# TensorE warm-up products around the second-phase routing fills, and a longer run of early row loads on the SP queue

A Trainium2 kernel in raw Bass, reviewed for correctness before it was run.

## The reference

~~~python
import numpy as np
import jax
import jax.numpy as jnp
def _softmax(x, axis=-1):
    return jax.nn.softmax(x, axis=axis)
def _gelu(x):
    return jax.nn.gelu(x, approximate=True)
def _silu(x):
    return jax.nn.silu(x)
def _sigmoid(x):
    return jax.nn.sigmoid(x)
def _layernorm(x, axis=-1, eps=1e-05):
    m = jnp.mean(x, axis=axis, keepdims=True)
    v = jnp.var(x, axis=axis, keepdims=True)
    return (x - m) / jnp.sqrt(v + eps)
def _scatter_add(tgt, idx, src, axis=0):
    return tgt.at[idx].add(src)
def _segment_sum(src, seg, n):
    return jax.ops.segment_sum(src, seg, n)
kernel_name = 'mk_flamingo_gated_d2_seqx_r8_fec106'
def setup_inputs(seed: int=0):
    np.random.seed(seed)
    _w = jnp.asarray
    def _rec_inputs():
        import jax
        import jax.numpy as jnp
        _rk = jax.random.key(seed)
        x = 0.5 + 0.2887 * jax.random.normal(jax.random.fold_in(_rk, 1), (4, 256, 256), jnp.float32)
        _lenS = 256 - jax.random.randint(jax.random.fold_in(_rk, 7), (4,), 0, max(1, 256 // 4) + 1, jnp.int32)
        _lenS2 = 256 - jax.random.randint(jax.random.fold_in(_rk, 8), (4,), 0, max(1, 256 // 4) + 1, jnp.int32)
        _ctx_512P = jax.random.normal(jax.random.fold_in(_rk, 11), (4, 16, 64), jnp.float32)
        _ctx_512c = jax.random.dirichlet(jax.random.fold_in(_rk, 511), 0.3 * jnp.ones((16,), jnp.float32), (4, 256))
        _ctx_512t = jnp.einsum('bsk,bkd->bsd', _ctx_512c, _ctx_512P)
        _ctx_512t = _ctx_512t * jax.lax.rsqrt(jnp.mean(jnp.square(_ctx_512t)) + 1e-12) * 0.953939
        ctx_512 = -0.000392918 + 0.999932 * (_ctx_512t + 0.3 * jax.random.normal(jax.random.fold_in(_rk, 611), (4, 256, 64), jnp.float32))
        _validS = jnp.arange(256)[None, :] < _lenS[:, None]
        _validS2 = jnp.arange(256)[None, :] < _lenS2[:, None]
        _causal = jnp.tril(jnp.ones((256, 256), dtype=bool))
        mask_SxS2_bk1 = jnp.broadcast_to(_validS2[0:1, :], (256, 256))
        mask_BxS2_bf0 = jnp.logical_not(jnp.ones((4, 256), dtype=bool))
        _g = jax.random.normal(jax.random.fold_in(_rk, 9001), (2, 2), jnp.float32)
        _g = jnp.sign(_g) * jnp.maximum(jnp.abs(_g), 1.0) + (_g == 0) * 1.0
        g_xattn = _g[0]
        g_ffn = _g[1]
        return (x, ctx_512, mask_SxS2_bk1, mask_BxS2_bf0, g_xattn, g_ffn)
    x, ctx_512, mask_SxS2_bk1, mask_BxS2_bf0, g_xattn, g_ffn = _rec_inputs()
    def _L0_xattn_setup():
        import jax, jax.numpy as jnp
        import numpy as np
        B, N, D = (16, 256, 64)
        H = 4
        TOP_K_RATIO = 0.3
        key = jax.random.key(seed)
        k1, k2, k3, k4 = jax.random.split(key, 4)
        h = jax.random.normal(k1, (B, N, D), dtype=jnp.float32)
        adj_raw = jax.random.uniform(k2, (B, N, N), dtype=jnp.float32)
        lim = 1.0 / np.sqrt(D)
        Wq = jax.random.uniform(k3, (D, D), minval=-lim, maxval=lim, dtype=jnp.float32)
        Wk = jax.random.uniform(k4, (D, D), minval=-lim, maxval=lim, dtype=jnp.float32)
        gamma_raw = jnp.float32(-0.85)
        return {'h': h, 'adj_raw': adj_raw, 'Wq': Wq, 'Wk': Wk, 'gamma_raw': gamma_raw}
    _L0_xattn_all = _L0_xattn_setup()
    _L0_xattn_in = {k: v for k, v in _L0_xattn_all.items() if k in ('Wq', 'Wk', 'gamma_raw')}
    del _L0_xattn_all
    def _L0_ffn_setup():
        import jax, jax.numpy as jnp
        import numpy as np
        NUM_EXPERTS = 4
        key = jax.random.key(seed)
        k1, k2, k3 = jax.random.split(key, 3)
        B, N, H = (8, 256, 256)
        E = NUM_EXPERTS
        I = H * 4 // E
        x = jax.random.normal(k1, (B, N, H), dtype=jnp.float32)
        gate_up_proj = jax.random.normal(k2, (E, H, 2 * I), dtype=jnp.float32) * 0.02
        down_proj = jax.random.normal(k3, (E, I, H), dtype=jnp.float32) * 0.02
        return {'x': x, 'gate_up_proj': gate_up_proj, 'down_proj': down_proj}
    _L0_ffn_all = _L0_ffn_setup()
    _L0_ffn_in = {k: v for k, v in _L0_ffn_all.items() if k in ('gate_up_proj', 'down_proj')}
    del _L0_ffn_all
    def _L1_xattn_setup():
        import jax, jax.numpy as jnp
        import numpy as np
        B, S, H = (8, 256, 64)
        key = jax.random.key(seed)
        kq, kk, kqc, kwq, kwk = jax.random.split(key, 5)
        q = jax.random.normal(kq, (B, S, H), dtype=jnp.float32)
        k = jax.random.normal(kk, (B, S, H), dtype=jnp.float32)
        qc_score = jax.random.uniform(kqc, (B, S, S), dtype=jnp.float32)
        attn_mask = jnp.triu(jnp.ones((S, S), dtype=bool), k=1)
        key_padding_mask = jnp.zeros((B, S), dtype=bool)
        scale = 1.0 / np.sqrt(H)
        Wq = jax.random.normal(kwq, (H, H), dtype=jnp.float32) * scale
        Wk = jax.random.normal(kwk, (H, H), dtype=jnp.float32) * scale
        bq = jnp.zeros((H,), dtype=jnp.float32)
        bk = jnp.zeros((H,), dtype=jnp.float32)
        return {'q': q, 'k': k, 'attn_mask': attn_mask, 'key_padding_mask': key_padding_mask, 'qc_score': qc_score, 'Wq': Wq, 'bq': bq, 'Wk': Wk, 'bk': bk}
    _L1_xattn_all = _L1_xattn_setup()
    _L1_xattn_in = {k: v for k, v in _L1_xattn_all.items() if k in ('Wq', 'bq', 'Wk', 'bk')}
    del _L1_xattn_all
    def _L1_ffn_setup():
        import jax, jax.numpy as jnp
        import numpy as np
        NUM_EXPERTS = 64
        TOP_K = 8
        HIDDEN = 256
        INTER = 96
        key = jax.random.key(seed)
        k1, k2, k3, k4, k5 = jax.random.split(key, 5)
        hidden_states = jax.random.normal(k1, (4, 32, HIDDEN), dtype=jnp.float32)
        gate_w = jax.random.normal(k2, (HIDDEN, NUM_EXPERTS), dtype=jnp.float32) * 0.02
        w_gate = jax.random.normal(k3, (NUM_EXPERTS, HIDDEN, INTER), dtype=jnp.float32) * 0.02
        w_up = jax.random.normal(k4, (NUM_EXPERTS, HIDDEN, INTER), dtype=jnp.float32) * 0.02
        w_down = jax.random.normal(k5, (NUM_EXPERTS, INTER, HIDDEN), dtype=jnp.float32) * 0.02
        return {'hidden_states': hidden_states, 'gate_w': gate_w, 'w_gate': w_gate, 'w_up': w_up, 'w_down': w_down}
    _L1_ffn_all = _L1_ffn_setup()
    _L1_ffn_in = {k: v for k, v in _L1_ffn_all.items() if k in ('gate_w', 'w_gate', 'w_up', 'w_down')}
    del _L1_ffn_all
    return {'x': x, 'ctx_512': ctx_512, 'mask_SxS2_bk1': mask_SxS2_bk1, 'mask_BxS2_bf0': mask_BxS2_bf0, 'g_xattn': g_xattn, 'g_ffn': g_ffn, 'L0_xattn_Wq': _L0_xattn_in['Wq'], 'L0_xattn_Wk': _L0_xattn_in['Wk'], 'L0_xattn_gamma_raw': _L0_xattn_in['gamma_raw'], 'L0_ffn_gate_up_proj': _L0_ffn_in['gate_up_proj'], 'L0_ffn_down_proj': _L0_ffn_in['down_proj'], 'L1_xattn_Wq': _L1_xattn_in['Wq'], 'L1_xattn_bq': _L1_xattn_in['bq'], 'L1_xattn_Wk': _L1_xattn_in['Wk'], 'L1_xattn_bk': _L1_xattn_in['bk'], 'L1_ffn_gate_w': _L1_ffn_in['gate_w'], 'L1_ffn_w_gate': _L1_ffn_in['w_gate'], 'L1_ffn_w_up': _L1_ffn_in['w_up'], 'L1_ffn_w_down': _L1_ffn_in['w_down']}
def reference(x, ctx_512, mask_SxS2_bk1, mask_BxS2_bf0, g_xattn, g_ffn, L0_xattn_Wq, L0_xattn_Wk, L0_xattn_gamma_raw, L0_ffn_gate_up_proj, L0_ffn_down_proj, L1_xattn_Wq, L1_xattn_bq, L1_xattn_Wk, L1_xattn_bk, L1_ffn_gate_w, L1_ffn_w_gate, L1_ffn_w_up, L1_ffn_w_down):
    import jax
    import jax.numpy as jnp
    def _L0_xattn_ref(h, adj_raw, Wq, Wk, gamma_raw):
        import jax, jax.numpy as jnp
        import numpy as np
        B, N, D = (16, 256, 64)
        H = 4
        TOP_K_RATIO = 0.3
        b, n, dm = h.shape
        d = dm // H
        Q = (h @ Wq.T).reshape(b, n, H, d).transpose(0, 2, 1, 3)
        K = (h @ Wk.T).reshape(b, n, H, d).transpose(0, 2, 1, 3)
        sim = jnp.einsum('bhnd,bhmd->bnm', Q, K) / (jnp.sqrt(jnp.float32(d)) * H)
        k = max(1, int(n * TOP_K_RATIO))
        topk_vals = jax.lax.top_k(sim, k)[0]
        threshold = topk_vals[:, :, -1:]
        sparse_mask = (sim >= threshold).astype(sim.dtype)
        A_learned = jax.nn.sigmoid(sim) * sparse_mask
        A_learned = (A_learned + jnp.swapaxes(A_learned, -1, -2)) * 0.5
        gamma = jax.nn.sigmoid(gamma_raw)
        return (1.0 - gamma) * adj_raw + gamma * A_learned
    def _L0_ffn_ref(x, gate_up_proj, down_proj):
        import jax, jax.numpy as jnp
        import numpy as np
        NUM_EXPERTS = 4
        B, N, H = x.shape
        E, _, two_I = gate_up_proj.shape
        I = two_I // 2
        G = N // E
        x4 = x.reshape(B, G, E, H)
        gu = jnp.einsum('bgeh,ehd->bged', x4, gate_up_proj)
        gate, up = (gu[..., :I], gu[..., I:])
        inter = jax.nn.silu(gate) * up
        out = jnp.einsum('bgei,eih->bgeh', inter, down_proj)
        return out.reshape(B, N, H)
    def _L1_xattn_ref(q, k, attn_mask, key_padding_mask, qc_score, Wq, bq, Wk, bk):
        import jax, jax.numpy as jnp
        import numpy as np
        B, S, H = (8, 256, 64)
        qp = jnp.einsum('bsh,oh->bso', q, Wq) + bq
        kp = jnp.einsum('bth,oh->bto', k, Wk) + bk
        scaling = jnp.asarray(float(H) ** (-0.5), dtype=qp.dtype)
        scores = jnp.einsum('bsh,bth->bst', qp, kp) * scaling
        scores = scores * qc_score
        mask = attn_mask[None, :, :] | key_padding_mask[:, None, :]
        scores = jnp.where(mask, -jnp.inf, scores)
        return jax.nn.softmax(scores, axis=-1)
    def _L1_ffn_ref(hidden_states, gate_w, w_gate, w_up, w_down):
        import jax, jax.numpy as jnp
        import numpy as np
        NUM_EXPERTS = 64
        TOP_K = 8
        HIDDEN = 256
        INTER = 96
        orig_shape = hidden_states.shape
        x = hidden_states.reshape(-1, orig_shape[-1])
        T = x.shape[0]
        router_logits = x @ gate_w
        probs = jax.nn.softmax(router_logits.astype(jnp.float32), axis=-1)
        top_vals, top_idx = jax.lax.top_k(probs, TOP_K)
        top_vals = top_vals / jnp.sum(top_vals, axis=-1, keepdims=True)
        rw = jnp.zeros((T, NUM_EXPERTS), dtype=x.dtype)
        rw = rw.at[jnp.arange(T)[:, None], top_idx].set(top_vals)
        g = jnp.einsum('th,ehi->tei', x, w_gate)
        u = jnp.einsum('th,ehi->tei', x, w_up)
        h = jax.nn.silu(g) * u
        h = h * rw[:, :, None]
        out = jnp.einsum('tei,eih->th', h, w_down)
        return out.reshape(orig_shape)
    x = x + jnp.tanh(g_xattn[0]) * _L0_xattn_ref(ctx_512, _layernorm(x, axis=-1), L0_xattn_Wq, L0_xattn_Wk, L0_xattn_gamma_raw)
    x = x + jnp.tanh(g_ffn[0]) * _L0_ffn_ref(_layernorm(x, axis=-1), L0_ffn_gate_up_proj, L0_ffn_down_proj)
    x = x + jnp.tanh(g_xattn[1]) * _L1_xattn_ref(ctx_512, ctx_512, mask_SxS2_bk1, mask_BxS2_bf0, _layernorm(x, axis=-1), L1_xattn_Wq, L1_xattn_bq, L1_xattn_Wk, L1_xattn_bk)
    x = x + jnp.tanh(g_ffn[1]) * _L1_ffn_ref(_layernorm(x, axis=-1), L1_ffn_gate_w, L1_ffn_w_gate, L1_ffn_w_up, L1_ffn_w_down)
    return x
_drawn_inputs = setup_inputs
def setup_inputs(seed=0):
    import zlib
    import numpy as np
    out = dict(_drawn_inputs(seed))
    spreads = {'g_ffn': (-1.0, 0.6), 'L1_xattn_bq': (0.0, 0.8), 'L1_xattn_bk': (0.0, 0.8)}
    factors = {'L0_ffn_gate_up_proj': 4.312,
     'L0_ffn_down_proj': 4.308,
     'L1_xattn_Wq': 3.083,
     'L1_xattn_Wk': 3.114,
     'L1_ffn_gate_w': 8.0,
     'L1_ffn_w_gate': 8.0,
     'L1_ffn_w_up': 8.0,
     'L1_ffn_w_down': 8.0}
    for name, (base, spread) in spreads.items():
        noise = np.random.default_rng([zlib.crc32(name.encode()), seed]).standard_normal(out[name].shape)
        drawn = base * np.exp(spread * noise) if base else spread * noise
        out[name] = jnp.asarray(drawn.astype(out[name].dtype))
    for name, factor in factors.items():
        out[name] = (out[name] * factor).astype(out[name].dtype)
    return out
~~~

## The kernel before

This version passed the check below.

Parts that the change does not touch are left out, as marked.

~~~python
from contextlib import ExitStack
import concourse.bass as bass
from concourse import mybir
F32 = mybir.dt.float32
U8 = mybir.dt.uint8
BF16 = mybir.dt.bfloat16
F16 = mybir.dt.float16
I32 = mybir.dt.int32
U32 = mybir.dt.uint32
ALU = mybir.AluOpType
ACT = mybir.ActivationFunctionType
P = 128
EPS = 1e-5
TOP_K_RATIO = 0.3
HEADS0 = 4
TOP_K_EXPERTS = 8
MASKED = -1e35
FLOOR = -1e30
REMOVED = -3e38
N_BANKS = 8
BANK = 512
PHASES = 2
CAP = 96
W_RING = 21
X_RING = 8
X_FIRST = 12
Y_RING = 8
G_RING = 8
OVER_AFTER = 30
TOTAL_AT = 20
SCATTERS_BACK = 3
LIST_FROM = 1
LIST_AT = 8
PAIRS_FROM = 11
LAST_AT = PAIRS_FROM + 3
SUM_FROM = 74
PAIR_FACTOR = 683
PAIR_SHIFT = 11
def gated_layers_kernel(nc, x, ctx_in, mask_ss, mask_bs, g_xattn, g_ffn, wq0, wk0, gamma_raw, gate_up, down,
                        wq1, bq1, wk1, bk1, router_w, w_gate_up, w_down, out):
    B, S, D = x.shape
    C = ctx_in.shape[2]
    NT = B * S // P
    HB = S // P
    NE0, _, GU = gate_up.shape
    I0 = GU // 2
    KC = D // P
    IC = I0 // P
    T = B * S
    NE, I1 = 2 * w_down.shape[0], w_down.shape[1]
    HALF = T // 2
    TE = HALF // NE0
    TOPK = max(1, int(S * TOP_K_RATIO))
    ROUNDS = -(-TOPK // 8)
    SIM_SCALE = 1.0 / (float(C // HEADS0) ** 0.5 * HEADS0)
    SCORE_SCALE = float(C) ** -0.5
    x_f = x.rearrange("b s d -> (b s) d").rearrange("(t p) d -> p t d", p=P)
    out_f = out.rearrange("b s d -> (b s) d").rearrange("(t p) d -> p t d", p=P)
    ctx_f = ctx_in.rearrange("b s d -> (b s) d").rearrange("(t p) d -> p t d", p=P)
    NR = PHASES * NE
    REGION = -(-(T // PHASES) // CAP) * CAP
    NP = NE // 2
    PAIRS = PHASES * NP
    UNITS = 2 * PAIRS
    HT = NT // PHASES
    MAX_OVER = T * TOP_K_EXPERTS // CAP + 1
    def pair_of_experts(p):
        return NP - 1 - p if p < NP else p - NP
    PAIR_ROWS, OVER_ROWS = 2 * CAP, 2 * (REGION - CAP)
    Y_OVER = (-(-(T * TOP_K_EXPERTS) // CAP // 2) * 2 + 2) * CAP
    SPARE = Y_OVER
    X_B = SPARE + PAIR_ROWS
    Y_A = X_B + NP * PAIR_ROWS
    X_OVER = Y_A + NP * PAIR_ROWS
    ROWS = X_OVER + PAIRS * OVER_ROWS
    OVER_KEYS = PAIRS * OVER_ROWS
    def pair_row(p):
        return pair_of_experts(p) * PAIR_ROWS + (0 if p < NP else X_B)
    def y_row(p):
        return pair_of_experts(p) * PAIR_ROWS + (Y_A if p < NP else X_B)
    def w_slot(p):
        return (p if p < NP else NP - 1 - pair_of_experts(p)) % W_RING
    def w_round(p):
        return p // W_RING + 1 if p < NP else len(range(w_slot(p), NP, W_RING)) + (p - NP) // W_RING
    rows_dram = nc.dram_tensor("expert_rows", [ROWS + PAIR_ROWS, D], F32, kind="Internal").ap()
    with ExitStack() as stack:
        def sb(name, shape, dt=F32):
            return stack.enter_context(nc.sbuf_tensor(name, shape, dt))
        def sem(name):
            return stack.enter_context(nc.semaphore(name))
        ident = sb("ident", [P, P])
        xs = sb("xs", [P, NT, D])
        ctx_rows = sb("ctx_rows", [P, NT, C])
        ctx_t = sb("ctx_t", [C, T])
        w_rows = sb("w_rows", [C, 4, C])
        w_t = sb("w_t", [C, 4, C])
        bias1 = sb("bias1", [C, 2])
        proj_rows = sb("proj_t", [P, 4, T])
        proj_t = proj_rows[0:C]
        sim = sb("sim", [P, NT, S])
        work = sb("work", [P, NT, S])
        top8 = sb("top8", [P, NT, ROUNDS, 8])
        adj = sb("adj", [P, NT, S])
        scores = sb("scores", [P, NT, S])
        x3 = scores
        mask_s8 = sb("mask_s8", [P, HB, S], U8)
# ... lines 107 to 174 left out
        last_key = sb("last_key", [HT * TOP_K_EXPERTS, 1])
        pair_keys = sb("pair_keys", [1, X_FIRST, TOP_K_EXPERTS - 1])
        picks_needed = sb("picks_needed", [1, X_FIRST], I32)
        over_of = sb("over_of", [P, 8])
        over_of_i = sb("over_of_i", [P, 2], I32)
# ... lines 180 to 184 left out
        WG, WD = 2 * KC * 2 * I1, 2 * D
# ... lines 186 to 222 left out
        psum = stack.enter_context(nc.psum_tensor("psum", [P, N_BANKS, BANK], F32))
# ... lines 224 to 234 left out
        top8_ready, rest_ready = sem("top8_ready"), sem("rest_ready")
        ab_ready = sem("ab_ready")
        xn_ready = sem("xn_ready")
        h0_ready = sem("h0_ready")
        ebias_ready, exp_ready, dead_ready = sem("ebias_ready"), sem("exp_ready"), sem("dead_ready")
        l_neg_ready, e_ready, rw_ready = sem("l_neg_ready"), sem("e_ready"), sem("rw_ready")
        consts_ready, rows_ready, rows_cleared = sem("consts_ready"), sem("rows_ready"), sem("rows_cleared")
        x3_ready, x_rows_ready = sem("x3_ready"), sem("x_rows_ready")
        chosen_ready, place_ready = sem("chosen_ready"), sem("place_ready")
        placed_a = [sem(f"placed_a{k}") for k in range(TOP_K_EXPERTS)]
        picks_done = sem("picks_done")
        picks_known = sem("picks_known")
        placed_b = [sem(f"placed_b{b}") for b in range(B // 2)]
        x_landed = [sem(f"x_landed{n}") for n in range(X_RING)]
        w_landed = [sem(f"w_landed{n}") for n in range(W_RING)]
        y_landed = [sem(f"y_landed{n}") for n in range(Y_RING)]
        xt_filled, xt_copied, gu_filled = sem("xt_filled"), sem("xt_copied"), sem("gu_filled")
        silu1_ready, h_ready, y_filled, y_ready = sem("silu1_ready"), sem("h_ready"), sem("y_filled"), sem("y_ready")
        over_diag_ready, over_list_filled, over_ready = sem("over_diag_ready"), sem("over_list_filled"), sem("over_ready")
        over_x, over_w, over_landed = sem("over_x"), sem("over_w"), sem("over_landed")
        over_xt_filled, over_xt_copied, over_gu_filled = sem("over_xt_filled"), sem("over_xt_copied"), sem("over_gu_filled")
        over_silu_ready, over_h_ready = sem("over_silu_ready"), sem("over_h_ready")
        over_y_filled, over_y_ready, over_begun = sem("over_y_filled"), sem("over_y_ready"), sem("over_begun")
        gather_at_ready, summed = sem("gather_at_ready"), sem("summed")
        gather_landed = [sem(f"gather_landed{n}") for n in range(G_RING)]
        late_landed = [sem(f"late_landed{n}") for n in range(TOP_K_EXPERTS - 1 + HT)]
        pick_pairs_ready, last_turned, last_found, last_row = sem("pick_pairs_ready"), sem("last_turned"), sem("last_found"), sem("last_row")
        late_diag_ready, late_summed = sem("late_diag_ready"), sem("late_summed")
        pairs_ready, y_done = sem("pairs_ready"), sem("y_done")
        stored = sem("stored")
        fills = []
        def add_fill(name, engine):
            fills.append((name, engine))
            return len(fills) - 1
        F_CTX, F_PROJ, F_SIM, F_SCORE = {}, {}, {}, {}
        F_CTX[0] = add_fill("ctx", "act")
        F_W = add_fill("w", "dve")
        F_PROJ[0, 0], F_PROJ[1, 0] = add_fill("q0", "act"), add_fill("k0", "dve")
        F_SIM[0], F_SIM[1] = add_fill("sim", "dve"), add_fill("sim", "act")
        F_CTX[1] = add_fill("ctx", "act")
        F_PROJ[0, 1], F_PROJ[1, 1] = add_fill("q0", "act"), add_fill("k0", "act")
        F_SIM[2], F_SIM[3] = add_fill("sim", "act"), add_fill("sim", "act")
        for w in (2, 3):
            for half in range(2):
                F_PROJ[w, half] = add_fill("proj", "act")
        for b in range(B):
            F_SCORE[b] = add_fill("score", "act")
        F_ADJT, F_XNT, F_YT, F_XNT2, F_LOGIT = {}, {}, {}, {}, {}
        F_GATE, F_UP, F_DOWN = {}, {}, {}
        def add_gate_up_fills(q):
            F_GATE[q], F_UP[q] = add_fill("gate", "act"), add_fill("up", "act")
        def add_down_fill(q):
            F_DOWN[q] = add_fill("down", "act")
        for fill, name, who in ((F_ADJT, "adjt", "dve"), (F_XNT, "xnt", "act")):
            for b in (0, 1):
                fill[b] = add_fill(name, who)
        for q in range(NE0):
            if q == NE0 - 1:
                F_ADJT[2] = add_fill("adjt", "dve")
            add_gate_up_fills(q)
            if q:
                add_down_fill(q - 1)
        add_down_fill(NE0 - 1)
        F_XNT[2] = add_fill("xnt", "act")
        F_ADJT[3] = add_fill("adjt", "dve")
        F_YT[0], F_YT[1] = add_fill("yt", "dve"), add_fill("yt", "dve")
        F_XNT[3] = add_fill("xnt", "act")
        add_gate_up_fills(NE0)
        for q in range(NE0 + 1, 2 * NE0 - 1):
            add_gate_up_fills(q)
            add_down_fill(q - 1)
        F_XNT2[0], F_XNT2[1] = add_fill("xnt2", "act"), add_fill("xnt2", "act")
        add_gate_up_fills(2 * NE0 - 1)
        F_LOGIT[0], F_LOGIT[1] = add_fill("logit", "act"), add_fill("logit", "act")
        add_down_fill(2 * NE0 - 2)
        add_down_fill(2 * NE0 - 1)
        F_RANK = {}
        F_RANK[0], F_RANK[1] = add_fill("rank", "dve"), add_fill("rank", "dve")
        F_YT[2], F_YT[3] = add_fill("yt", "dve"), add_fill("yt", "dve")
        F_ORDER = [add_fill("order", "dve") for _ in range(2)]
        F_XNT2[2], F_LOGIT[2] = add_fill("xnt2", "act"), add_fill("logit", "act")
        F_XNT2[3] = add_fill("xnt2", "act")
        F_RANK[2] = add_fill("rank", "dve")
        F_LOGIT[3] = add_fill("logit", "act")
        F_RANK[3] = add_fill("rank", "dve")
        F_COUNT = add_fill("count", "dve")
        def emptied(eng, i):
            who = fills[i][1]
            n = sum(1 for f in fills[:i + 1] if f[1] == who)
            eng.wait_ge(evac[who], n)
        def bank(i):
            return psum[:, i % N_BANKS, :]
        LAYERNORMS = ((0, None), (1, 0), (1, 1), (1, 2), (1, 3), (2, 0), (2, 1), (3, 0), (3, 1), (2, 2), (2, 3), (3, 2), (3, 3))
        def layernorm_count(n, b):
            return LAYERNORMS.index((n, b)) + 1
        def tiles_of(b):
            return range(0, NT) if b is None else range(b * HB, (b + 1) * HB)
        def span(b):
            return slice(tiles_of(b).start, tiles_of(b).stop)
        def xn_t_view(k, b, permuted):
            if permuted:
                return xn_t[:, k].rearrange("p (f e b g) -> p f e b g", f=2, e=NE0, b=B // 2)[:, b // 2, :, b % 2, :]
            return xn_t[:, k, b * S:(b + 1) * S]
        def xn_bank_view(i, k, permuted):
            src = bank(i)[:, k * S:(k + 1) * S]
            return src.rearrange("p (g e) -> p e g", e=NE0) if permuted else src
        def need(eng, semaphore, n):
            if not (isinstance(n, int) and n <= 0):
                eng.wait_ge(semaphore, n)
        def load_over(eng):
            eng.wait_ge(over_ready, 1)
            return eng.value_load(over_total[0:1, 0:1], min_val=1, max_val=MAX_OVER)
        def load_over_entry(eng, n, j, most):
            return eng.value_load(over_list[0:1, n, bass.ds(j, 1)], min_val=0, max_val=most)
        OVER_XT, OVER_Y, OVER_GU = 6, 6, 7
        LATE_BANKS = (0, 1, 6, 7)
        def pick_of(n):
            phase, m = n // (HT * TOP_K_EXPERTS), n % (HT * TOP_K_EXPERTS)
            return phase * HT + m % HT, (TOP_K_EXPERTS - 1 - m // HT)
        PICKS = NT * TOP_K_EXPERTS
        def late_sem(k, t):
            return late_landed[TOP_K_EXPERTS - 1 - k + (t - HT if k == 0 else 0)]
        block = stack.enter_context(nc.Block())
        @block.sync
        def _(sp):
            sp.dma_start(ctx_rows[:], ctx_f).then_inc(ld["ctx"], 16)
            for i, w in enumerate((wq0, wk0, wq1, wk1)):
                sp.dma_start(w_rows[:, i, :], w).then_inc(ld["w"], 16)
            sp.dma_start(bias1[:, 0:1], bq1.rearrange("(c a) -> c a", a=1)).then_inc(ld["bias"], 16)
            sp.dma_start(bias1[:, 1:2], bk1.rearrange("(c a) -> c a", a=1)).then_inc(ld["bias"], 16)
            sp.dma_start(xs[:], x_f).then_inc(ld["x"], 16)
            sp.dma_start(gates[:, 0:2], g_xattn.rearrange("(a n) -> a n", a=1).to_broadcast([P, 2])).then_inc(ld["gates"], 16)
            sp.dma_start(gates[:, 2:4], g_ffn.rearrange("(a n) -> a n", a=1).to_broadcast([P, 2])).then_inc(ld["gates"], 16)
            sp.dma_start(gates[:, 4:5], gamma_raw.to_broadcast([P, 1])).then_inc(ld["gates"], 16)
            sp.dma_start(mask_s8[:], mask_ss.rearrange("(h p) m -> p h m", p=P)).then_inc(ld["ms"], 16)
            sp.dma_start(mask_b8[:].rearrange("p b s -> p (b s)"), mask_bs.rearrange("(a b) s -> a (b s)", a=1).to_broadcast([P, B * S])).then_inc(ld["mb"], 16)
            for e in range(NE0):
                sp.dma_start(gu_w[:, e], gate_up[e].rearrange("(k p) n -> p k n", p=P)).then_inc(ld["gu"], 16)
            for e in range(NE0):
                sp.dma_start(down_w[:, e], down[e].rearrange("(k p) n -> p k n", p=P)).then_inc(ld["down"], 16)
            sp.dma_start(router[:], router_w.rearrange("(k p) n -> p k n", p=P)).then_inc(ld["router"], 16)
            def load_weights(p):
                if NP <= p < NP + W_RING:
                    return
                n, e = w_slot(p), pair_of_experts(p)
                if p >= NP:
                    sp.wait_ge(y_filled, 2 * (p - W_RING) + 2)
                sp.dma_start(wgu[n].rearrange("p h k n -> p (h k n)"), w_gate_up[e].rearrange("p h n -> p (h n)")).then_inc(w_landed[n], 16)
                sp.dma_start(wd[n].rearrange("p h d -> p (h d)"), w_down[e].rearrange("p h d -> p (h d)")).then_inc(w_landed[n], 16)
            def load_first_rows(p):
                n = p % X_RING
                if p == 0:
                    sp.wait_ge(picks_done, 2)
                else:
                    if p == 1:
                        sp.wait_ge(picks_known, 1)
                    sp.wait_ge(picks_done, sp.value_load(picks_needed[0:1, p:p + 1], min_val=1, max_val=TOP_K_EXPERTS))
                    sp.sem_inc(over_begun, 1)
                if p >= X_RING:
                    sp.wait_ge(xt_filled, 2 * (p - X_RING) + 2)
                sp.dma_start(x_slots[n].rearrange("p h d -> p (h d)"),
# ... lines 396 to 435 left out
            for p in range(19, W_RING):
                load_weights(p)
            for p in range(4, X_FIRST):
                load_first_rows(p)
            for p in range(W_RING, NP):
# ... lines 441 to 464 left out
        def _(pool):
            pool.memset(ident[:], 0.0).then_inc(ident_zero, 1)
            pool.wait_ge(ident_zero, 1)
            pool.affine_select(out=ident[:], in_=ident[:], compare_op=ALU.not_equal, fill=1.0, base=0,
                               pattern=[[-1, P]], channel_multiplier=1).then_inc(ident_ready, 1)
            pool.memset(empty_rows[:], 0.0).then_inc(rows_ready, 1)
# ... lines 471 to 473 left out
            pool.memset(ones_f[:], 1.0).then_inc(consts_ready, 1)
            pool.iota(row_id[:], [[0, 1]], base=0, channel_multiplier=1, allow_small_or_imprecise_dtypes=True).then_inc(consts_ready, 1)
            pool.memset(twos_b[:], 2.0).then_inc(consts_ready, 1)
            pool.iota(over_base[:].rearrange("p (q h) -> p q h", h=2), [[OVER_ROWS // 2, PAIRS], [0, 2]], base=0, channel_multiplier=0, allow_small_or_imprecise_dtypes=True).then_inc(consts_ready, 1)
            for n in range(PHASES):
                for h in range(2):
                    pool.iota(first_row[:, n].rearrange("p (q h) -> p q h", h=2)[:, :, h], [[PAIR_ROWS, NP]], base=OVER_KEYS + 1 + h + (1 - n) * X_B,
                              channel_multiplier=0, allow_small_or_imprecise_dtypes=True).then_inc(consts_ready, 1)
                pool.iota(over_step[:, n].rearrange("p (q h) -> p q h", h=2), [[OVER_ROWS - PAIR_ROWS, NP], [0, 2]],
                          base=n * NP * OVER_ROWS - PAIR_ROWS - OVER_KEYS - (1 - n) * X_B,
                          channel_multiplier=0, allow_small_or_imprecise_dtypes=True).then_inc(consts_ready, 1)
            pool.iota(pair_keys[:], [[-PAIR_ROWS, X_FIRST], [0, TOP_K_EXPERTS - 1]], base=OVER_KEYS + 1 + (NP - 1) * PAIR_ROWS,
                      channel_multiplier=0, allow_small_or_imprecise_dtypes=True).then_inc(consts_ready, 1)
            pool.wait_ge(consts_ready, 13)
            pool.affine_select(out=before[:], in_=twos_b[:], compare_op=ALU.is_gt, fill=0.0, base=0,
# ... lines 489 to 593 left out
        def _(pe):
            def begin(i):
                if i >= N_BANKS:
                    emptied(pe, i - N_BANKS)
            pe.wait_ge(ident_ready, 1)
            def transpose_ctx(half):
                begin(F_CTX[half])
                for t in range(NT // 2):
                    last = pe.transpose(bank(F_CTX[half])[0:C, t * P:(t + 1) * P], ctx_rows[:, half * (NT // 2) + t, :], ident[:])
                last.then_inc(bank_filled, 1)
            def project(w, half):
                i = F_PROJ[w, half]
                begin(i)
                pe.matmul(bank(i)[0:C, :], w_t[:, w, :], ctx_t[:, half * HALF:(half + 1) * HALF], start=True, stop=True).then_inc(bank_filled, 1)
            def query_times_key(layer, fill, b):
                begin(fill[b])
                for h in range(HB):
                    t = b * HB + h
                    last = pe.matmul(bank(fill[b])[:, h * S:(h + 1) * S], proj_t[:, 2 * layer, t * P:(t + 1) * P],
                                     proj_t[:, 2 * layer + 1, b * S:(b + 1) * S], start=True, stop=True)
                last.then_inc(bank_filled, 1)
            pe.wait_ge(ld["ctx"], 16)
            transpose_ctx(0)
            pe.wait_ge(ld["w"], 64)
            begin(F_W)
            for i in range(4):
                last = pe.transpose(bank(F_W)[0:C, i * C:(i + 1) * C], w_rows[:, i, :], ident[0:C, 0:C])
            last.then_inc(bank_filled, 1)
            emptied(pe, F_W)
# ... lines 623 to 640 left out
            def transpose_adj(b):
                i = F_ADJT[b]
                begin(i)
                pe.wait_ge(adj_ready, HB * (b + 1))
                for h in range(HB):
                    for m in range(HB):
                        last = pe.transpose(bank(i)[:, h * S + m * P:h * S + (m + 1) * P],
                                            adj[:, b * HB + m, h * P:(h + 1) * P], ident[:])
                last.then_inc(bank_filled, 1)
            def transpose_normed(fill, rows, ready, b):
                i = fill[b]
                begin(i)
                pe.wait_ge(ready, HB * (b + 1))
                for k in range(KC):
                    for h in range(HB):
                        last = pe.transpose(bank(i)[:, k * S + h * P:k * S + (h + 1) * P],
                                            rows[:, b * HB + h, k * P:(k + 1) * P], ident[:])
                last.then_inc(bank_filled, 1)
            def expert_down0(q):
                i = F_DOWN[q]
                begin(i)
                pe.wait_ge(h0_ready, q + 1)
                for hc in range(KC):
# ... lines 664 to 667 left out
            def expert_gate_up0(q):
                half, e = q // NE0, q % NE0
                for part, fill in enumerate((F_GATE[q], F_UP[q])):
                    begin(fill)
                    for ic in range(IC):
                        for k in range(KC):
                            c = part * I0 + ic * P
                            last = pe.matmul(bank(fill)[:, ic * TE:(ic + 1) * TE], gu_w[:, e, k, c:c + P],
                                             xn_t[:, k, half * HALF + e * TE:half * HALF + (e + 1) * TE], start=k == 0, stop=k == KC - 1)
                    last.then_inc(bank_filled, 1)
            def transpose_y0(b):
                emptied(pe, F_DOWN[b // 2 * NE0 + NE0 - 1])
                i = F_YT[b]
                begin(i)
                for h in range(HB):
                    for k in range(KC):
                        t = b * HB + h
                        last = pe.transpose(bank(i)[:, h * D + k * P:h * D + (k + 1) * P],
                                            y0_t[:, k, t * P:(t + 1) * P], ident[:])
                last.then_inc(bank_filled, 1)
            def router_logits(b):
                i = F_LOGIT[b]
                emptied(pe, F_XNT2[b])
                begin(i)
                for h in range(HB):
                    t = b * HB + h
                    for k in range(KC):
                        last = pe.matmul(bank(i)[:, h * NE:(h + 1) * NE], xn_t[:, k, t * P:(t + 1) * P], router[:, k, :],
                                         start=k == 0, stop=k == KC - 1)
                last.then_inc(bank_filled, 1)
            transpose_adj(0)
            transpose_adj(1)
            transpose_normed(F_XNT, xn, xn_ready, 0)
            transpose_normed(F_XNT, xn, xn_ready, 1)
            pe.wait_ge(ld["gu"], 16 * NE0)
            pe.wait_ge(ld["down"], 16 * NE0)
            emptied(pe, F_XNT[1])
            for q in range(NE0):
                if q == NE0 - 1:
                    transpose_adj(2)
                expert_gate_up0(q)
                if q:
                    expert_down0(q - 1)
            expert_down0(NE0 - 1)
            transpose_normed(F_XNT, xn, xn_ready, 2)
            transpose_adj(3)
            transpose_y0(0)
            transpose_y0(1)
            transpose_normed(F_XNT, xn, xn_ready, 3)
            emptied(pe, F_XNT[3])
            expert_gate_up0(NE0)
            for q in range(NE0 + 1, 2 * NE0 - 1):
                expert_gate_up0(q)
                expert_down0(q - 1)
            transpose_normed(F_XNT2, x_rows, x_rows_ready, 0)
            transpose_normed(F_XNT2, x_rows, x_rows_ready, 1)
            expert_gate_up0(2 * NE0 - 1)
            pe.wait_ge(ld["router"], 16)
            router_logits(0)
            router_logits(1)
            expert_down0(2 * NE0 - 2)
            expert_down0(2 * NE0 - 1)
            def rank_rows(b):
                i = F_RANK[b]
                begin(i)
                pe.wait_ge(chosen_ready, b + 1)
                for h in range(HB):
                    t = b * HB + h
                    at = bank(i)[:, h * NE:(h + 1) * NE]
                    first = t // (NT // PHASES) * (NT // PHASES)
                    for n in range(first, t):
                        pe.matmul(at, twos_b[:], chosen[:, n, :], start=n == first, stop=False)
                    last = pe.matmul(at, before[:], chosen[:, t, :], start=t == first, stop=True)
                last.then_inc(bank_filled, 1)
            pe.wait_ge(consts_ready, 14)
            rank_rows(0)
            rank_rows(1)
            transpose_y0(2)
            transpose_y0(3)
            begin(F_ORDER[0])
            pe.wait_ge(place_ready, B // 2)
            pe.transpose(bank(F_ORDER[0])[0:HT * TOP_K_EXPERTS, 0:P], place8[:, 0:HT].rearrange("p t k -> p (t k)"), ident[:]).then_inc(bank_filled, 1)
            begin(F_ORDER[1])
            emptied(pe, F_ORDER[0])
            pe.matmul(bank(F_ORDER[1])[0:1, 0:HT * TOP_K_EXPERTS], last_key[:], ident[0:HT * TOP_K_EXPERTS, 0:HT * TOP_K_EXPERTS],
                      start=True, stop=True).then_inc(bank_filled, 1)
            transpose_normed(F_XNT2, x_rows, x_rows_ready, 2)
            router_logits(2)
            transpose_normed(F_XNT2, x_rows, x_rows_ready, 3)
            rank_rows(2)
            router_logits(3)
            rank_rows(3)
            begin(F_COUNT)
            for t in range(NT):
                phase, n = t // (NT // PHASES), t % (NT // PHASES)
                last = pe.matmul(bank(F_COUNT)[:, (1 - phase) * NE:(2 - phase) * NE], ones_b[:], chosen[:, t, :],
                                 start=n == 0, stop=n == NT // PHASES - 1)
            last.then_inc(bank_filled, 1)
            emptied(pe, F_COUNT)
            emptied(pe, F_LOGIT[B - 1])
            def transpose_slots(u):
                p, h = u // 2, u % 2
                if h == 0:
                    pe.wait_ge(x_landed[p % X_RING], 16 * (p // X_RING + 1))
                need(pe, xt_copied, u - 1)
                for k in range(KC):
                    last = pe.transpose(psum[:, h, k * CAP:(k + 1) * CAP], x_slots[p % X_RING][:, h, k * P:(k + 1) * P],
                                        ident[0:CAP, 0:CAP])
                last.then_inc(xt_filled, 1)
            def gate_up1(u):
                p, h = u // 2, u % 2
                pe.wait_ge(xt_copied, u + 1)
                if h == 0:
                    pe.wait_ge(w_landed[w_slot(p)], 32 * w_round(p))
                need(pe, h_ready, u - 1)
                for part in range(2):
                    for k in range(KC):
                        last = pe.matmul(psum[0:I1, 2 + h, part * CAP:(part + 1) * CAP], wgu[w_slot(p)][:, h, k, part * I1:(part + 1) * I1],
                                         x_slots_t[:, h, k, :], start=k == 0, stop=k == KC - 1)
                last.then_inc(gu_filled, 1)
            def down1(u):
                p, h = u // 2, u % 2
                pe.wait_ge(h_ready, u + 1)
                need(pe, y_ready, u - 1)
                pe.matmul(psum[0:CAP, 4 + h, 0:D], h1_t[:, h], wd[w_slot(p)][:, h], start=True, stop=True).then_inc(y_filled, 1)
            def list_over():
                pe.wait_ge(over_diag_ready, 1)
                pe.matmul(psum[:, OVER_GU, 0:3 * P], ones_f[:], over_diag[:].rearrange("p n j -> p (n j)"),
                          start=True, stop=True).then_inc(over_list_filled, 1)
            def turn_last_pairs():
                pe.wait_ge(pick_pairs_ready, 1)
                pe.transpose(psum[0:HT * TOP_K_EXPERTS, OVER_GU, 0:P], pick_pair[:, HT:NT].rearrange("p t k -> p (t k)"), ident[:]).then_inc(last_turned, 1)
            def last_pairs_row():
                pe.wait_ge(last_found, 1)
                n = HT * TOP_K_EXPERTS
                pe.matmul(psum[0:1, OVER_GU, 0:n], last_pair_of[:], ident[0:n, 0:n], start=True, stop=True).then_inc(last_row, 1)
            def run_over(total_over):
                with pe.Fori(0, total_over) as j:
                    pe.wait_ge(over_x, j * 16 + 16)
                    pe.wait_ge(over_y_ready, j + 1)
                    pe.sem_inc(over_begun, 1)
                    for k in range(KC):
                        last = pe.transpose(psum[:, OVER_XT, k * CAP:(k + 1) * CAP], over_x_row[:, k * P:(k + 1) * P], ident[0:CAP, 0:CAP])
                    last.then_inc(over_xt_filled, 1)
                    pe.wait_ge(over_xt_copied, j + 1)
                    pe.wait_ge(over_w, j * 32 + 32)
                    pe.sem_inc(over_begun, 1)
                    for part in range(2):
                        for k in range(KC):
                            last = pe.matmul(psum[0:I1, OVER_GU, part * CAP:(part + 1) * CAP], over_wgu[:, k, part * I1:(part + 1) * I1],
                                             over_x_t[:, k, :], start=k == 0, stop=k == KC - 1)
                    last.then_inc(over_gu_filled, 1)
                    pe.wait_ge(over_h_ready, j + 1)
                    pe.sem_inc(over_begun, 1)
                    pe.matmul(psum[0:CAP, OVER_Y, KC * CAP:KC * CAP + D], over_h, over_wd, start=True, stop=True).then_inc(over_y_filled, 1)
            transpose_slots(0)
            transpose_slots(1)
            for u in range(UNITS):
                if u == LIST_AT:
                    list_over()
                if u == LAST_AT:
                    turn_last_pairs()
                if u == LAST_AT + 4:
                    last_pairs_row()
                if u == TOTAL_AT:
                    total_over = load_over(pe)
                if u == 2 * OVER_AFTER:
                    run_over(total_over)
                gate_up1(u)
                if u:
                    down1(u - 1)
                if u + 2 < UNITS:
                    transpose_slots(u + 2)
# ... lines 841 to 850 left out
        def _(act):
# ... lines 852 to 938 left out
            for b in (0, 1):
                evacuate_xnt(F_XNT, True, b)
            for q in range(NE0):
                silu_and_up0(q)
# ... lines 943 to 946 left out
            for b in (2, 3):
                normalise(1, b)
                evacuate_xnt(F_XNT, True, b)
            exp_scores(0)
            exp_scores(1)
# ... lines 952 to 1011 left out
            def load_rows(p):
                n = p % X_RING
                if p == X_FIRST:
                    for placed in placed_a:
                        act.wait_ge(placed, 16 * HT)
# ... lines 1017 to 1022 left out
            for u in range(UNITS):
# ... lines 1024 to 1030 left out
                if u % 2:
                    if X_FIRST <= u // 2 + X_RING < PAIRS:
                        load_rows(u // 2 + X_RING)
                elif u:
# ... lines 1035 to 1039 left out
            for n in range(PICKS // 2):
                t, k = pick_of(PICKS // 2 + n)
                act.activation(late_diag[:, n], ident[:], ACT.Copy, scale=pick_w[:, t, k:k + 1]).then_inc(late_diag_ready, 1)
        @block.vector
        def _(dve):
# ... lines 1045 to 1167 left out
            def count_picks():
                farthest, later = over_of[0:1, 0:TOP_K_EXPERTS], list_scratch[0:1, 0, 0:X_FIRST * (TOP_K_EXPERTS - 1)].rearrange("p (n k) -> p n k", n=X_FIRST)
                filled(F_ORDER[1])
                dve.tensor_reduce(farthest, bank(F_ORDER[1])[0:1, 0:HT * TOP_K_EXPERTS].rearrange("p (t k) -> p k t", t=HT),
                                  mybir.AxisListType.X, ALU.max).then_inc(evac["dve"], 1)
                emptied(dve, F_ORDER[1])
                link(dve.tensor_tensor(later, farthest[:, 1:].rearrange("p (a k) -> p a k", a=1).to_broadcast([1, X_FIRST, TOP_K_EXPERTS - 1]),
                                       pair_keys[:], ALU.is_ge))
                link(dve.tensor_reduce(list_scratch[0:1, 1, 0:X_FIRST], later, mybir.AxisListType.X, ALU.add))
                dve.tensor_scalar(picks_needed[:], list_scratch[0:1, 1, 0:X_FIRST], 1.0, None, ALU.add).then_inc(picks_known, 1)
            keep_top(1)
            for b in (0, 1):
# ... lines 1180 to 1219 left out
            def list_over(step):
# ... lines 1221 to 1255 left out
                elif step == 9:
                    dve.tensor_scalar(over_diag[:, 0], ident[:], first, None, ALU.mult)
                    dve.tensor_scalar(over_diag[:, 1], ident[:], pair, None, ALU.mult)
                    dve.tensor_scalar(over_diag[:, 2], ident[:], second, None, ALU.mult).then_inc(over_diag_ready, 1)
                elif step == 12:
                    dve.wait_ge(over_list_filled, 1)
# ... lines 1262 to 1333 left out
            FIND_FROM = PAIRS_FROM + 3 * B
            FIND_STEPS = 5 * HT + 5
# ... lines 1336 to 1380 left out
_INS = ["x", "ctx_512", "mask_SxS2_bk1", "mask_BxS2_bf0", "g_xattn", "g_ffn", "L0_xattn_Wq", "L0_xattn_Wk",
        "L0_xattn_gamma_raw", "L0_ffn_gate_up_proj", "L0_ffn_down_proj", "L1_xattn_Wq", "L1_xattn_bq", "L1_xattn_Wk",
        "L1_xattn_bk", "L1_ffn_gate_w"]
def kernel(**inputs):
# ... lines 1385 to 1390 left out
    for name in _INS:
# ... lines 1392 to 1395 left out
        args.append(nc.dram_tensor(f"in_{name}", a.shape, _mybir.dt.from_np(a.dtype), kind="ExternalInput").ap())
# ... lines 1397 to 1402 left out
    for name, a in (("L1_ffn_w_gate_up", gate_up), ("L1_ffn_w_down", down)):
        a = _np.ascontiguousarray(a)
        arrays[f"in_{name}"] = a
        args.append(nc.dram_tensor(f"in_{name}", a.shape, _mybir.dt.from_np(a.dtype), kind="ExternalInput").ap())
    x = arrays["in_x"]
    out = nc.dram_tensor("out_0", x.shape, _mybir.dt.from_np(x.dtype), kind="ExternalOutput").ap()
# ... lines 1409 to 1412 left out
~~~

## The change

The change keeps TensorE's clock from falling back while it waits on routing work in the second phase. It issues throw-away identity products into a PSUM bank reserved as `F_WARM`, which no engine evacuates. It also raises `X_FIRST` from 12 to 16, so that SP loads four more pairs' rows as soon as the picks they need have been placed. Later row loads stay with ScalarE.

~~~diff
--- before.py
+++ after.py
@@ -22,9 +22,9 @@
 PHASES = 2
 CAP = 96
 W_RING = 21
 X_RING = 8
-X_FIRST = 12
+X_FIRST = 16
 Y_RING = 8
 G_RING = 8
 OVER_AFTER = 30
 TOTAL_AT = 20
@@ -311,8 +311,9 @@
         F_RANK = {}
         F_RANK[0], F_RANK[1] = add_fill("rank", "dve"), add_fill("rank", "dve")
         F_YT[2], F_YT[3] = add_fill("yt", "dve"), add_fill("yt", "dve")
         F_ORDER = [add_fill("order", "dve") for _ in range(2)]
+        F_WARM = add_fill("warm", "nobody")
         F_XNT2[2], F_LOGIT[2] = add_fill("xnt2", "act"), add_fill("logit", "act")
         F_XNT2[3] = add_fill("xnt2", "act")
         F_RANK[2] = add_fill("rank", "dve")
         F_LOGIT[3] = add_fill("logit", "act")
@@ -750,14 +751,22 @@
             begin(F_ORDER[1])
             emptied(pe, F_ORDER[0])
             pe.matmul(bank(F_ORDER[1])[0:1, 0:HT * TOP_K_EXPERTS], last_key[:], ident[0:HT * TOP_K_EXPERTS, 0:HT * TOP_K_EXPERTS],
                       start=True, stop=True).then_inc(bank_filled, 1)
+            def keep_warm(products):
+                for _ in range(products):
+                    pe.matmul(bank(F_WARM)[:, 0:P], ident[:], ident[:], start=True, stop=True)
+            begin(F_WARM)
+            keep_warm(24)
             transpose_normed(F_XNT2, x_rows, x_rows_ready, 2)
             router_logits(2)
+            keep_warm(4)
             transpose_normed(F_XNT2, x_rows, x_rows_ready, 3)
             rank_rows(2)
             router_logits(3)
+            keep_warm(4)
             rank_rows(3)
+            keep_warm(6)
             begin(F_COUNT)
             for t in range(NT):
                 phase, n = t // (NT // PHASES), t % (NT // PHASES)
                 last = pe.matmul(bank(F_COUNT)[:, (1 - phase) * NE:(2 - phase) * NE], ones_b[:], chosen[:, t, :],
~~~

## The check

The check is the build for the chip, then a run in the instruction-level simulator with its race detector on. The run must end, and the outputs must be finite and agree with the reference within bounds. The ways it can end:

A. it passes
B. a data race: two accesses to the same memory (SBUF, PSUM or DRAM) that nothing orders, a PSUM bank conflict among them
C. a semaphore race: a wait that different increments can meet, or an increment or clear that is not ordered with a wait and can change what the wait sees
D. deadlock or hang: instructions wait on each other for ever, whether the build finds the cycle, the simulator stops, or the run times out
E. NaN or inf turns up in an output or on the way
F. wrong values: finite, but they differ from the reference by more than the check allows
G. a read of memory that was never written or still holds another tile's data, or an access out of bounds
H. the build refuses the kernel: no space, an operand or instruction that the hardware rules do not allow, or a check of the builder such as low-precision accumulation
I. the chip stops the program with an error

## The review, before the run

**Least trusted: the fill numbering against `bank_filled`.**
- Every fill takes its index from `fills`. That index sets its bank (`i % N_BANKS`).
- - Every visible PE fill but that of `F_WARM` ends with one `.then_inc(bank_filled, 1)`, and fills are issued in list order. One shared counter serves both consumers.
- The body of `filled` is not shown. The only wait that fits is `bank_filled >= i + 1`.

Counting the list with B = 4 and NE0 = 4:
- `F_ORDER` takes 61 and 62, and `F_WARM` takes 63.
- `F_XNT2[2]` moves from 63 to 64, `F_LOGIT[2]` to 65, and so on up to `F_COUNT` at 70.

After `F_ORDER[1]`, `bank_filled` stands at 63. `keep_warm` issues `pe.matmul(bank(F_WARM)[:, 0:P], ident[:], ident[:], start=True, stop=True)` with no increment. `transpose_normed(F_XNT2, x_rows, x_rows_ready, 2)` then raises the counter to 64.

ScalarE, the evacuator of fill 64, waits for 65. PE goes on to `router_logits(2)`, whose first wait is `emptied(pe, F_XNT2[b])` with b = 2, so it needs that evacuation. The increment to 65 comes only at the end of `router_logits(2)`. PE waits for ScalarE and ScalarE waits for PE.

No other engine increments `bank_filled` in the code shown, and the diff leaves `filled` alone. Escape would need a `filled` that already skips fills owned by "nobody", an owner that did not exist before.

**Evacuation counts.** `emptied` counts only fills with the same owner, so a "nobody" fill shifts no act or dve count. `evac["nobody"]` would be looked up only by a `begin` of fill 71. The last fill is 70, so the key is never used.

**Bank of the warm products.** 63 % 8 is bank 7. `begin(F_WARM)` waits for fill 55, `F_DOWN[6]`, to be emptied by ScalarE. Fills 64 to 70 use banks 0 to 6, so the later `keep_warm` calls touch no live fill. Each product is 128 columns of fp32 with `start=True`, inside one bank. Safe.

**Hand-over to the expert loop.** `emptied(pe, F_COUNT)` and `emptied(pe, F_LOGIT[B - 1])` still cover the last evacuation of each engine. The raw banks 0 to 7 are therefore free whatever the shift. Bank 7 is next written by PE itself in `list_over`. Safe.

**`X_FIRST` = 16, the split of loads.**
- SP takes pairs 0 to 15. ScalarE starts at `X_FIRST <= u // 2 + X_RING`, so pair 16 is loaded at u = 17. No pair is missed or loaded twice.
- SP's last wait is `xt_filled >= 16` for p = 15. PE supplies it at u = 13, needing only pairs 0 to 7. No cycle.
- Weight loads from pair 21 queue behind this and are needed much later.

**`X_FIRST` = 16, the early-pick test.**
- `pair_keys` and `picks_needed` are sized by the constant.
- All sixteen pairs lie below `NP` = 32, so the descending key formula still holds.
- `list_scratch[0:1, 0, 0:X_FIRST * (TOP_K_EXPERTS - 1)]` grows from 84 to 112 columns. The declaration is hidden. A width of `NR` = 128 would hold it.
- SP makes four more `value_load` calls, a small register risk.

**Numerics and initialisation.** The warm output is never read, and `ident` is ready from the first PE wait. No result depends on these products.

Chances: A 8%, B 2%, C 2%, D 83%, E 0.5%, F 1%, G 1%, H 2%, I 0.5%.

Forecast: D

## The result

The version deadlocked.

~~~text
DeadlockException: Deadlock detected!
simulate(): machine quiescent with 23 timeline(s) still parked — deadlock:
  core 0 I-158: parked on SemWait { wait: SyncWait { sync_type: semaphore, id: 140, ant_name: Some("x3_ready"), wait_mode: sem_ge_imm, wait_value: Some(8), wait_reg: None }, receive_overhead_ns: 0 }
  core 0 I-1859: parked on SemWait { wait: SyncWait { sync_type: semaphore, id: 113, ant_name: Some("act_evac"), wait_mode: sem_ge_imm, wait_value: Some(49), wait_reg: None }, receive_overhead_ns: 12 }
  core 0 I-3912: parked on SemWait { wait: SyncWait { sync_type: semaphore, id: 112, ant_name: Some("bank_filled"), wait_mode: sem_ge_imm, wait_value: Some(65), wait_reg: None }, receive_overhead_ns: 8 }
  core 0 I-3913: parked on DeviceAcquire { device: Engine { engine: Activation, component: WAIT_STAGE }, role: OTHER, parts: DeviceParts { mask: 65535, mode: 0 } }
  core 0 I-3915: parked on DeviceAcquire { device: Engine { engine: Activation, component: WAIT_STAGE }, role: OTHER, parts: DeviceParts { mask: 65535, mode: 0 } }
  core 0 I-3916: parked on DeviceAcquire { device: Engine { engine: Activation, component: WAIT_STAGE }, role: OTHER, parts: DeviceParts { mask: 65535, mode: 0 } }
  core 0 I-3918: parked on DeviceAcquire { device: Engine { engine: Activation, component: WAIT_STAGE }, role: OTHER, parts: DeviceParts { mask: 65535, mode: 0 } }
  core 0 I-3919: parked on DeviceAcquire { device: Engine { engine: Activation, component: WAIT_STAGE }, role: OTHER, parts: DeviceParts { mask: 65535, mode: 0 } }
  core 0 I-3921: parked on DeviceAcquire { device: Engine { engine: Activation, component: WAIT_STAGE }, role: OTHER, parts: DeviceParts { mask: 65535, mode: 0 } }
  core 0 I-3923: parked on DeviceAcquire { device: Engine { engine: Activation, component: WAIT_STAGE }, role: OTHER, parts: DeviceParts { mask: 65535, mode: 0 } }
  core 0 I-3924: parked on DeviceAcquire { device: Engine { engine: Activation, component: WAIT_STAGE }, role: OTHER, parts: DeviceParts { mask: 65535, mode: 0 } }
  core 0 I-3931: parked on DeviceAcquire { device: Engine { engine: Activation, component: ISSUE_QUEUE }, role: OTHER, parts: DeviceParts { mask: 65535, mode: 0 } }
  core 0 I-5578: parked on SemWait { wait: SyncWait { sync_type: semaphore, id: 113, ant_name: Some("act_evac"), wait_mode: sem_ge_imm, wait_value: Some(50), wait_reg: None }, receive_overhead_ns: 7 }
  core 0 I-5579: parked on DeviceAcquire { device: Engine { engine: DVE, component: WAIT_STAGE }, role: OTHER, p
~~~

## The repair

A later version passed the same check. Against the failing version:

~~~diff
--- before.py
+++ after.py
@@ -748,21 +748,22 @@
             begin(F_ORDER[0])
             pe.wait_ge(place_ready, B // 2)
             pe.transpose(bank(F_ORDER[0])[0:HT * TOP_K_EXPERTS, 0:P], place8[:, 0:HT].rearrange("p t k -> p (t k)"), ident[:]).then_inc(bank_filled, 1)
             begin(F_ORDER[1])
             emptied(pe, F_ORDER[0])
             pe.matmul(bank(F_ORDER[1])[0:1, 0:HT * TOP_K_EXPERTS], last_key[:], ident[0:HT * TOP_K_EXPERTS, 0:HT * TOP_K_EXPERTS],
                       start=True, stop=True).then_inc(bank_filled, 1)
             def keep_warm(products):
                 for _ in range(products):
-                    pe.matmul(bank(F_WARM)[:, 0:P], ident[:], ident[:], start=True, stop=True)
+                    last = pe.matmul(bank(F_WARM)[:, 0:P], ident[:], ident[:], start=True, stop=True)
+                return last
             begin(F_WARM)
-            keep_warm(24)
+            keep_warm(24).then_inc(bank_filled, 1)
             transpose_normed(F_XNT2, x_rows, x_rows_ready, 2)
             router_logits(2)
             keep_warm(4)
             transpose_normed(F_XNT2, x_rows, x_rows_ready, 3)
             rank_rows(2)
             router_logits(3)
             keep_warm(4)
             rank_rows(3)
             keep_warm(6)
~~~

## Why

**The lines.** `F_WARM = add_fill("warm", "nobody")` puts one more entry in `fills`. The products that fill it, `pe.matmul(bank(F_WARM)[:, 0:P], ident[:], ident[:], start=True, stop=True)`, carry no `.then_inc(bank_filled, 1)`. Every other fill whose PE code is shown to its end ends with exactly one such increment.

**The numbers.** Counting the `add_fill` calls with B = 4 and NE0 = 4:

- `F_ORDER` holds 61 and 62.
- `F_WARM` holds 63.
- `F_XNT2[2]` holds 64, which was 63 before the change.
- `F_LOGIT[2]` holds 65.

The evacuator of fill i waits for `bank_filled` to reach i + 1. The body of `filled` is left out, but the message shows this value: the parked wait on `bank_filled` is for 65, which is fill 64 plus one.

PE issues fills 0 to 62, which brings the counter to 63. The 24 warm products add nothing. `transpose_normed(F_XNT2, x_rows, x_rows_ready, 2)` brings it to 64, and there it stays.

**The cycle, in code order.**

- PE has finished the transposes of fill 64 and enters `router_logits(2)`. It stops at `emptied(pe, F_XNT2[b])`. Its next `last.then_inc(bank_filled, 1)`, the one that would make 65, stands at the end of that function, after the wait.
- ScalarE owns fill 64. It waits for `bank_filled` 65 before it evacuates the bank. Its increment of the evacuation count comes after that wait.

PE therefore waits for an evacuation that ScalarE will not begin, and ScalarE waits for an increment that PE will not reach.

**The message.** The act-owned fills up to and including 64 number 49, so `act_evac` 49 is `emptied` of `F_XNT2[2]`. I-1859 is parked on that value. The engine is not printed, but the PE code shows exactly this wait at this place.

I-3912 is the wait for 65. The instructions parked behind it hold for the Activation wait stage and issue queue. I-5578 waits for `act_evac` 50, the count after `F_LOGIT[2]`, and the next parked instruction is on DVE. It is a victim further down. I-158 on `x3_ready` 8 looks like another victim, but its code is left out.

The shift would not have healed later. The list has 71 fills and PE would give 70 increments, so the wait for `F_COUNT`, number 70, could never be met.

**The repair.** `keep_warm` now keeps its product in `last` and ends with `return last`. The call becomes `keep_warm(24).then_inc(bank_filled, 1)`. Fill 63 then makes the counter 64, fill 64 makes it 65, and ScalarE's wait is met.

This is a cure. The rule that fill i ends with the counter at i + 1 holds again for every fill. The three later calls, `keep_warm(4)` twice and `keep_warm(6)`, rightly stay without an increment: they write the same fill, and a second increment would let later waits pass one fill early.

`X_FIRST = 16` is not in the repair's diff, so it stands in the version that passed and had no part in the deadlock. The "nobody" owner stands as well. It shifts no act or dve count, and its count would be looked up only by a `begin` of fill 71, which does not exist.

**Not settled.** Leaving the warm bank out of `fills` and picking a free bank by hand would also restore the count. Not run. Nothing shown says whether the warm products gain time.

## On a chip

A chip would hang too: each engine runs its own instruction stream and meets the others only through semaphores, as the Trainium skill's "Trainium Architecture — The Big Picture" states, and here the increment to 65 stands behind a wait that depends on it. "Debugging Trainium Hangs" lists an unsatisfiable set of semaphore waits among the causes of a kernel hang, which ends in an execution timeout; no chip run is shown.

## The review in hindsight

The review named the fault and the letter. The deciding step was to number the fills and set that number against the increments: "After `F_ORDER[1]`, `bank_filled` stands at 63", then "ScalarE, the evacuator of fill 64, waits for 65."

It then placed PE's wait before PE's next increment: "The increment to 65 comes only at the end of `router_logits(2)`." That turns a count that is off by one into a closed cycle. The tool's values, 65 on `bank_filled` and 49 on `act_evac`, are the ones this count gives.

The body of `filled` was left out. The review inferred its threshold from the visible pattern, said so, and named a form of it that would have escaped. The message bears the inference out. It also judged `X_FIRST` = 16 free of a cycle and without a missed load, and the repaired version keeps that value and passes. No real flaw stands out.

## What to carry to other kernels

Where one shared semaphore counts events and each waiter derives its threshold from an index in a list, every list entry owes exactly one increment, even an entry that nobody reads. When a change adds an entry, recount the increments up to the next waiter and compare them with its threshold. Then look at whether the next increment, the one that would now reach that threshold, stands after a wait that depends on that same waiter; if it does, the run deadlocks. Work that writes the same entry again must not increment a second time.
